# A change to a kernel

A Trainium2 kernel in raw Bass. Each change is traced through the code before it is run; then its result is given, and at the end why.

## The inputs

From the reference program:

~~~python
kernel_name = 'mk_xattn_ffn_d4_seqx_r8_e30cd0'
~~~

The reference program's inputs, by name, type and shape:

~~~text
x: float32 [4, 256, 128]
ctx_1024: float32 [4, 1601, 128]
mask_SxS2_fk1: float32 [256, 1601]
mask_1x1xSxS2_ik0: int32 [1, 1, 256, 1601]
L0_xattn_Wq: float32 [128, 128]
L0_xattn_bq: float32 [128]
L0_xattn_Wk: float32 [128, 128]
L0_xattn_bk: float32 [128]
L0_xattn_Wv: float32 [128, 128]
L0_xattn_bv: float32 [128]
L0_xattn_Wo: float32 [128, 128]
L0_xattn_bo: float32 [128]
L0_ffn_w_gate: float32 [512, 128]
L0_ffn_w_up: float32 [512, 128]
L0_ffn_w_down: float32 [128, 512]
L1_xattn_Wk: float32 [128, 128]
L1_xattn_Wv: float32 [128, 128]
L1_xattn_bv: float32 [128]
L1_xattn_Wq: float32 [128, 128]
L1_xattn_bq: float32 [128]
L1_xattn_Wo: float32 [128, 128]
L1_xattn_bo: float32 [128]
L1_ffn_ln1_w: float32 [128]
L1_ffn_ln1_b: float32 [128]
L1_ffn_w_qkv: float32 [128, 384]
L1_ffn_w_proj: float32 [128, 128]
L1_ffn_ln2_w: float32 [128]
L1_ffn_ln2_b: float32 [128]
L1_ffn_gate_w: float32 [128, 8]
L1_ffn_gate_b: float32 [8]
L1_ffn_w1: float32 [8, 128, 512]
L1_ffn_w2: float32 [8, 512, 128]
L2_xattn_w_q: float32 [128, 1024]
L2_xattn_w_k: float32 [128, 1024]
L2_xattn_w_v: float32 [128, 1024]
L2_xattn_w_o: float32 [1024, 128]
L2_ffn_clip_x: float32 [1]
L2_ffn_clip_down: float32 [1]
L2_ffn_w_gate: float32 [352, 128]
L2_ffn_w_up: float32 [352, 128]
L2_ffn_w_down: float32 [128, 352]
L3_xattn_Wq: float32 [128, 128]
L3_xattn_bq: float32 [128]
L3_xattn_Wk: float32 [128, 128]
L3_xattn_bk: float32 [128]
L3_xattn_Wv: float32 [128, 128]
L3_xattn_bv: float32 [128]
L3_xattn_Wo: float32 [128, 128]
L3_xattn_bo: float32 [128]
L3_ffn_U1: float32 [128, 32]
L3_ffn_V1: float32 [32, 512]
L3_ffn_b1: float32 [512]
L3_ffn_U2: float32 [512, 32]
L3_ffn_V2: float32 [32, 128]
L3_ffn_b2: float32 [128]
~~~

## The kernel

This version passes the check below. Parts that the changes do not touch are left out, as marked.

~~~python
from contextlib import ExitStack
import numpy as np
import concourse.bass as bass
from concourse import mybir
F32 = mybir.dt.float32
BF16 = mybir.dt.bfloat16
I32 = mybir.dt.int32
ALU = mybir.AluOpType
ACT = mybir.ActivationFunctionType
X = mybir.AxisListType.X
P = 128
D = 128
B, S, SC = 4, 256, 1601
TT = B * S // P
KT = (SC + P - 1) // P
SCP = KT * P
HEADS = 16
# ... lines 18 to 24 left out
EXPERTS, HID = 8, 512
VCOLS = 9
TWO_ONES = float(np.array([0x3F803F80], np.uint32).view(np.float32)[0])
MAX_ROW = 96
FF3, RANK = 512, 32
def pipelined(eng, total, unroll, lag, step, peel=1):
# ... lines 31 to 40 left out
    def __init__(self, eng, sem, per_step=0):
        self.eng, self.sem, self.per_step = eng, sem, per_step
# ... lines 43 to 51 left out
        self.nc, self.ctx, self.inp = nc, ctx, inp
# ... lines 53 to 57 left out
        self.ident = self.sb(ctx, "ident", [P, P], F32)
        self.identb = self.sb(ctx, "identb", [P, P], BF16)
        self.ones = self.sb(ctx, "ones", [P, P], F32)
        self.eps = self.sb(ctx, "eps", [P, 1], F32)
        self.bank = [ctx.enter_context(nc.psum_tensor(f"bank{i}", [P, 512], F32)) for i in range(4)]
        self.wide = [ctx.enter_context(nc.psum_tensor(f"wide{i}", [P, 1024], F32)) for i in range(2)]
        self.bank += [w[:, 512 * i:512 * (i + 1)] for w in self.wide for i in range(2)]
    def sb(self, ctx, name, shape, dt):
        return ctx.enter_context(self.nc.sbuf_tensor(name, shape, dt))
    def sem(self, name):
        self.sems.append(self.nc.alloc_semaphore(name=name))
        return self.sems[-1]
# ... lines 70 to 75 left out
    loaded, made = core.sem("start_loaded"), core.sem("start_made")
    with nc.Block() as block:
        @block.sync
        def _(sp):
            sp.dma_start(core.x[:, :, :], core.inp["x"].rearrange("(t p) d -> p t d", p=P)).then_inc(loaded, 16)
            sp.dma_start(core.ident[:, :], core.inp["ident"]).then_inc(loaded, 16)
            sp.wait_ge(loaded, 16 * 2)
        @block.vector
        def _(dve):
            dve.memset(core.ones[:, :], 1.0)
            dve.memset(core.eps[:, :], LN_EPS)
            dve.wait_ge(loaded, 16 * 2)
            dve.tensor_copy(core.identb[:, :], core.ident[:, :]).then_inc(made, 1)
            dve.wait_ge(made, 1)
def layernorm_stage(core, name, src, dst, dstT=None, affine=None, loads=()):
    nc = core.nc
    loaded, affine_in = core.sem(name + "_loaded"), core.sem(name + "_affine_in")
    chain, dev_ready, dev_done = core.sem(name + "_chain"), core.sem(name + "_var"), core.sem(name + "_std")
    normed, turned, copied = core.sem(name + "_normed"), core.sem(name + "_turned"), core.sem(name + "_copied")
# ... lines 95 to 101 left out
        block = ctx.enter_context(nc.Block())
        @block.sync
        def _(sp):
            n = 0
            if affine:
                for i in range(2):
                    sp.dma_start(wb[:, i, :], affine[i].partition_broadcast(P)).then_inc(affine_in, 16)
            for tile, dram in loads:
                sp.dma_start(tile, dram).then_inc(loaded, 16)
                n += 1
            if n:
                sp.wait_ge(loaded, 16 * n)
        @block.scalar
        def _(act):
            act.wait_ge(dev_ready, 1)
            act.activation(std[:, :], var[:, :], ACT.Sqrt).then_inc(dev_done, 1)
            if dstT is not None:
                act.wait_ge(turned, 1)
                act.activation(dstT[:, 0:512], core.bank[0][:, :], ACT.Copy).then_inc(copied, 1)
        @block.tensor
        def _(pe):
            if dstT is not None:
                for t in range(TT):
                    pe.wait_ge(normed, t + 1)
                    ins = pe.transpose(core.bank[t // 4][:, (t % 4) * P:(t % 4 + 1) * P], dst[:, t, :], core.ident[:, :])
                    if t % 4 == 3:
                        ins.then_inc(turned, 1)
# ... lines 129 to 172 left out
    part1, rest, part2, part3 = (core.sem(name + s) for s in ("_part1", "_rest", "_part2", "_part3"))
# ... lines 174 to 185 left out
        block = ctx.enter_context(nc.Block())
# ... lines 187 to 310 left out
def attention_stage(core, name, acc, wo, heads, dh, nk, load_operands, dmas, load_values, scores_rhs, lhs, vtile, mask):
    nc = core.nc
    units, kts = B * heads, (nk + P - 1) // P
    tiles = 2 * units
    UN = 8
    RING = UN // 2
    EXP, TURN, RECIP, PV, OUT, ACC = 1, 3, 3, 4, 5, 6
# ... lines 318 to 322 left out
    lanes = min(P // col_tile, kts)
    loaded = [core.sem(f"{name}_loaded{i}") for i in range(RING)]
    v_loaded = [core.sem(f"{name}_v_loaded{i}") for i in range(RING)]
# ... lines 326 to 328 left out
     acc_done, setup, passed) = (core.sem(f"{name}_{s}") for s in names)
# ... lines 330 to 334 left out
        prT = core.sb(ctx, name + "_prT", [P, 2, kts, P], F32)
        mx = core.sb(ctx, name + "_mx", [P, 2, nch], F32)
        nmx = core.sb(ctx, name + "_nmx", [P, 4], F32)
        tot = core.sb(ctx, name + "_tot", [P, 4], F32)
        rtot = core.sb(ctx, name + "_rtot", [P, 4], F32)
        u_sb = core.sb(ctx, name + "_u", [P, 2, P], F32)
        block = ctx.enter_context(nc.Block())
# ... lines 342 to 345 left out
        def place(u):
            return (u // heads, u % heads) if heads > 1 else (u, 0)
# ... lines 348 to 351 left out
        def _(sp):
            def step(v, k):
                u = RING * v + k
                if not isinstance(v, int) or v > 0:
                    sp.wait_ge(scores_ready, nch * (2 * u - 6))
                load_operands(sp, *place(u), k, loaded[k])
                if not isinstance(v, int) or v > 0:
                    sp.wait_ge(pv_done, 2 * u - 6)
                load_values(sp, *place(u), k, v_loaded[k])
            pipelined(sp, units, RING, 0, step)
# ... lines 362 to 491 left out
def turned_attention_stage(core, name, acc, wo, nk, ring, share, lags, load_operands, dmas, load_values, ks, qs, qx, vs, mask,
                           maskT):
    nc = core.nc
    ROWS, EXP, PV, OUT, ACC = lags
# ... lines 496 to 505 left out
    lanes = min(4, kts)
    per = npc // ng
    o_at, r_at = min(1, ng - 1), min(2, ng - 1)
    loaded = [core.sem(f"{name}_loaded{i}") for i in range(ring // share)]
    v_loaded = [core.sem(f"{name}_v_loaded{i}") for i in range(ring // share)]
# ... lines 511 to 513 left out
     u_out, wo_done, recip_done, acc_done, setup, passed) = (core.sem(f"{name}_{s}") for s in names)
# ... lines 515 to 521 left out
        prT = core.sb(ctx, name + "_prT", [P, 2, kts, S], F32)
        mx = core.sb(ctx, name + "_mx", [P, 2, 2, npc // 2], F32) if mask else None
        nmx = core.sb(ctx, name + "_nmx", [P, 2, 2], F32)
        rest = core.sb(ctx, name + "_rest", [P, 2], F32)
        zero = core.sb(ctx, name + "_zero", [P, 2], F32)
        parts = core.sb(ctx, name + "_parts", [P, 2, 2, 3], BF16)
        rtot = core.sb(ctx, name + "_rtot", [P, 2, 2], F32)
        u_sb = core.sb(ctx, name + "_u", [P, 2, S], F32)
        block = ctx.enter_context(nc.Block())
# ... lines 531 to 534 left out
        def place(v, k, lag):
            u = ring * v + k - lag
            if share == 1:
                return u // HEADS, u % HEADS
            return (k - lag) % B, ring // B * v + (k - lag) // B
        @block.sync
        def _(sp):
            def step(v, k):
                u = ring * v + share * k
                if not isinstance(v, int) or v > 0:
                    sp.wait_ge(turned_ready, ng * (u - ring + share))
                load_operands(sp, *place(v, share * k, 0), k, loaded[k])
                if not isinstance(v, int) or v > 0:
                    sp.wait_ge(pv_done, u - ring + share)
                load_values(sp, *place(v, share * k, 0), k, v_loaded[k])
            pipelined(sp, units // share, ring // share, 0, step)
# ... lines 551 to 721 left out
    spread, mixed, added = core.sem(name + "_spread"), core.sem(name + "_mixed"), core.sem(name + "_added")
# ... lines 723 to 725 left out
        block = ctx.enter_context(nc.Block())
        @block.tensor
        def _(pe):
            pe.wait_ge(spread, 1)
            pe.matmul(core.bank[0][:, 0:D], bvb[:, :], wo_t, start=True, stop=True).then_inc(mixed, 1)
        @block.vector
        def _(dve):
            dve.tensor_scalar(bvb[:, :], core.ones[:, :], bv, None, ALU.mult).then_inc(spread, 1)
            dve.wait_ge(mixed, 1)
            dve.tensor_tensor(row[:, :], core.bank[0][:, 0:D], bo, ALU.add).then_inc(added, 1)
            dve.wait_ge(added, 1)
            dve.tensor_tensor(acc[:, :, :], acc[:, :, :], row[:, :].unsqueeze(1).broadcast_to([P, TT, D]),
                              ALU.add).then_inc(added, 1)
            dve.wait_ge(added, 2)
# ... lines 740 to 759 left out
        block = ctx.enter_context(nc.Block())
# ... lines 761 to 818 left out
            def values(v, k):
                b = 2 * v + k
                first = isinstance(v, int) and b == 0
                pe.wait_ge(ctx_in[k], 16 * (v + 1))
                for kt in range(KT):
                    for c, (at, w) in enumerate(halves):
                        n = kt * nh + c
                        if not (first and n < 2):
                            pe.wait_ge(v_evac, KT * nh * b + n - 1)
                        pe.matmul(vbank[(KT * nh * k + n) % 2][:, 0:w], ctxb[:, k, kt * P:(kt + 1) * P],
                                  wv[:, at:at + w], start=True, stop=True).then_inc(v_ready, 1)
            pipelined(pe, B, 2, 0, values)
        @block.scalar
        def _(act):
            def queries(v, k):
                m = 2 * v + k
                if not isinstance(v, int) or v > 0:
                    act.wait_ge(qk_stored[k], 16 * v)
                for j in range(per):
                    for c in range(2):
                        act.wait_ge(qk_ready, 2 * per * m + 2 * j + c + 1)
                        act.activation(qk[:, k, j, c * 512:(c + 1) * 512], qkbank[c][:, :], ACT.Copy).then_inc(qk_evac, 1)
            over_blocks(act, queries)
        @block.vector
        def _(dve):
            def queries(v, k):
                m = 2 * v + k
                if not isinstance(v, int) or v > 0:
                    dve.wait_ge(qk_ready, 2 * per * (m - 1))
                for c in range(2):
                    dve.wait_ge(q_ready, 2 * m + c + 1)
                    dve.tensor_scalar(qb[:, k, c * 512:(c + 1) * 512], qbank[c][:, :], bq, scale,
                                      ALU.add, ALU.mult).then_inc(q_evac, 1)
            over_blocks(dve, queries)
            def values(v, k):
                b = 2 * v + k
                if not isinstance(v, int) or v > 0:
                    dve.wait_ge(v_stored[k], 16 * v)
                for kt in range(KT):
                    for c, (at, w) in enumerate(halves):
                        n = kt * nh + c
                        dve.wait_ge(v_ready, KT * nh * b + n + 1)
                        dve.tensor_copy(vb[:, k, at // dh:(at + w) // dh, kt * dh:(kt + 1) * dh],
                                        vbank[(KT * nh * k + n) % 2][:, 0:w].rearrange("p (h d) -> p h d", d=dh)
                                        ).then_inc(v_evac, 1)
            pipelined(dve, B, 2, 0, values)
# ... lines 865 to 870 left out
     added) = (core.sem("ffn0_" + s) for s in names)
# ... lines 872 to 890 left out
        block = ctx.enter_context(nc.Block())
# ... lines 892 to 1004 left out
    logits_ready, up_ready, gelu_done, down_ready, added = (core.sem("moe_" + s) for s in names)
# ... lines 1006 to 1014 left out
        block = ctx.enter_context(nc.Block())
# ... lines 1016 to 1021 left out
        def _(sp):
            def step(v, k):
                e = 2 * v + k
                if not isinstance(v, int) or v > 0:
                    sp.wait_ge(down_ready, 2 * (e - 1))
                sp.dma_start(w1b[:, k, :], w1[e]).then_inc(w_in[k], 16)
                sp.dma_start(w2b[:, k, :, :], w2[e]).then_inc(w_in[k], 16)
            pipelined(sp, EXPERTS, 2, 0, step)
# ... lines 1030 to 1057 left out
        def _(act):
            def step(v, k):
                i = 4 * v + k
                for c in range(4):
                    act.wait_ge(up_ready, 4 * i + c + 1)
                    if c == 0 and not early(v, k, 0, 2):
                        act.wait_ge(down_ready, i - 1)
                    act.activation(hid[:, k % 2, c, :], up_bank[c][:, :], ACT.Gelu_apprx_tanh).then_inc(gelu_done, 1)
            pipelined(act, steps, 4, 0, step)
# ... lines 1067 to 1105 left out
        sb = lambda n, shape, dt: core.sb(ctx, "ffn2_" + n, shape, dt)
# ... lines 1107 to 1126 left out
        block = ctx.enter_context(nc.Block())
        bank = core.bank
# ... lines 1129 to 1239 left out
    p_ready, p_out, h_ready, gelu_done, q_ready, q_out, o_ready, biased, added, stored = (core.sem("ffn3_" + s) for s in names)
# ... lines 1241 to 1245 left out
        block = ctx.enter_context(nc.Block())
        bank = core.bank
        half = lambda c: slice(c * 512, (c + 1) * 512)
# ... lines 1249 to 1271 left out
        def _(act):
            for c in range(2):
                for i in range(NC):
                    act.wait_ge(h_ready, NC * c + i + 1)
                    act.activation(hT[:, c, i, :], bank[2 + i][:, :], ACT.Gelu_apprx_tanh, bias=b1[:, i:i + 1]).then_inc(gelu_done, 1)
# ... lines 1277 to 1291 left out
        def _(sp):
            out = core.inp["out"].rearrange("(t p) d -> p t d", p=P)
            for c in range(2):
                sp.wait_ge(added, c + 1)
                sp.dma_start(out[:, 4 * c:4 * c + 4, :], core.x[:, 4 * c:4 * c + 4, :]).then_inc(stored, 16)
            sp.wait_ge(stored, 32)
def small_head_layer(core, name, acc, mask_tile, turned, from_ctx, qkv_w, worep, qk_bias, v_bias, wo_t, bo, late_loads=()):
# ... lines 1299 to 1302 left out
    k_parts = nc.dram_tensor(name + "_k_parts", (nb, HEADS, 3, 8, cols), BF16, kind="Internal").ap()
    q_stack = nc.dram_tensor(name + "_q_stack", (HEADS, 3, 3, 8, B * S), BF16, kind="Internal").ap()
    v_rows = nc.dram_tensor(name + "_v_rows", (nb, P, HEADS, cols // P * VCOLS), F32, kind="Internal").ap()
    STACK = 72
# ... lines 1307 to 1309 left out
    with ExitStack() as ctx:
        half = (share * nk + 1) // 2
        words = [core.sb(ctx, name + n, [P, slots * w], F32) for n, w in (("_ks", half), ("_qs", share * S // 2),
                                                                          ("_qx", share * S // 2))]
        ks, qs, qx = (w[:, :].bitcast(BF16).rearrange("p (s c) -> p s c", s=slots) for w in words)
        vs = core.sb(ctx, name + "_vs", [P, slots, share * kts, VCOLS], F32)
# ... lines 1316 to 1339 left out
        else:
            def cut(tile, k, n, start, size):
# ... lines 1342 to 1347 left out
def quad_attention_stage(core, name, acc, wot, load_operands, load_values, ks, qx, vs, mask, maskT):
    nc = core.nc
    UNITS, QUADS = B * HEADS, B * HEADS // 4
    RING, PRT, V_RING = 6, 6, 3
    TURN = 3
    half = (SC + 1) // 2
    PIECES = [(qt, at, min(half, SC - at)) for qt in range(2) for at in (0, half)]
# ... lines 1355 to 1360 left out
     recip_done, normed, mixed, mixed_out, out_ready, added, setup) = (core.sem(f"{name}_{s}") for s in names)
    loaded = [core.sem(f"{name}_loaded{i}") for i in range(RING)]
    v_loaded = [core.sem(f"{name}_v_loaded{i}") for i in range(V_RING)]
    S_WIDE, W_BANK, U_BANK, R_BANK = core.wide, core.bank[0:2], core.bank[2], core.bank[3]
    LAST = UNITS + TURN + 4
    with ExitStack() as ctx:
        junk = core.sb(ctx, name + "_junk", [P, 2, half], F32)
        prT = core.sb(ctx, name + "_prT", [P, PRT, KT, S], F32)
        mx = core.sb(ctx, name + "_mx", [P, 2, 2, 2, 2], F32)
        nmx = core.sb(ctx, name + "_nmx", [P, 2, 2, 2], F32)
        rest = core.sb(ctx, name + "_rest", [P, 2, 2], F32)
        zero = core.sb(ctx, name + "_zero", [P, 2, 2], F32)
        parts = core.sb(ctx, name + "_parts", [P, 2, 2, 2, 3], BF16)
        u_sb = core.sb(ctx, name + "_u", [P, S], F32)
        rtot = core.sb(ctx, name + "_rtot", [P, 2, 4], F32)
        heads_out = core.sb(ctx, name + "_heads", [P, 2, D], F32)
        outT = core.sb(ctx, name + "_outT", [P, S], F32)
        block = ctx.enter_context(nc.Block())
# ... lines 1379 to 1387 left out
        def _(sp):
            for u in range(UNITS):
                b, h = u // HEADS, u % HEADS
                if u >= RING:
                    sp.wait_ge(turned, NG * (u - RING + 1))
                load_operands(sp, b, h, u % RING, loaded[u % RING])
                if u % 4 == 0:
                    q = u // 4
                    if q >= V_RING:
                        sp.wait_ge(pv_done, q - V_RING + 1)
                    load_values(sp, b, h, q % V_RING, v_loaded[q % V_RING])
        @block.tensor
        def _(pe):
            def score_piece(s, n):
# ... lines 1402 to 1407 left out
                qt, at, w = PIECES[n]
# ... lines 1409 to 1413 left out
            def turned_group(s, g):
# ... lines 1415 to 1423 left out
                for j in range(m):
                    at, keys = (kt + j) * P, min(P, SC - (kt + j) * P)
# ... lines 1426 to 1429 left out
            def rows(s):
# ... lines 1431 to 1443 left out
            def values(s):
# ... lines 1445 to 1460 left out
            def turn_u(s):
                if quad_chunk(s) is None or quad_chunk(s)[1] != len(CHUNKS) - 1:
                    return
                q = quad_chunk(s)[0]
                pe.wait_ge(u_out, q + 1)
                for qt in range(2):
                    ins = pe.transpose(U_BANK[:, S + qt * P:S + (qt + 1) * P], u_sb[:, qt * P:(qt + 1) * P], core.ident[:, :])
                ins.then_inc(u_turned, 1)
            def mix(s):
                b = batch_end(s)
                if b is None:
                    return
                pe.wait_ge(normed, 4 * b + 4)
                p = min((s - 1) // 2, UNITS // 2)
                pe.wait_ge(rows_in, p)
                for qt in range(2):
                    ins = pe.transpose(R_BANK[:, qt * P:(qt + 1) * P], heads_out[:, qt, :], core.ident[:, :])
                ins.then_inc(mixed, 1)
            def output(s):
                b = batch_end(s)
                if b is None:
                    return
                pe.wait_ge(mixed_out, b + 1)
                for qt in range(2):
                    ins = pe.matmul(R_BANK[:, S + qt * P:S + (qt + 1) * P], outT[:, qt * P:(qt + 1) * P], wot,
                                    start=True, stop=True)
                ins.then_inc(out_ready, 1)
# ... lines 1488 to 1505 left out
        def _(act):
            def exponent(s, g):
# ... lines 1508 to 1512 left out
                keys = min(P, SC - kt * P)
# ... lines 1514 to 1520 left out
            for s in range(LAST):
                for g in range(NG):
# ... lines 1523 to 1529 left out
                    if g == 3 and pair_rows(s) is not None:
                        p = pair_rows(s)
                        at = 2 * p % RING
# ... lines 1533 to 1536 left out
                    if g == 3 and batch_end(s) is not None:
                        b = batch_end(s)
                        act.wait_ge(mixed, b + 1)
                        if b > 0:
                            act.wait_ge(out_ready, b)
                        act.activation(outT[:, :], R_BANK[:, 0:S], ACT.Copy).then_inc(mixed_out, 1)
        @block.gpsimd
        def _(pool):
            pool.memset(zero[:, :, :], 0.0).then_inc(cut, 1)
            pool.wait_ge(cut, 1)
            for p in range(UNITS // 2):
                c = p % 2
                high, mid, low = (parts[:, c, :, :, i] for i in range(3))
                pool.wait_ge(max_ready, p + 1)
                if p >= 2:
                    pool.wait_ge(rows_ready, p - 1)
                pool.tensor_tensor(high, nmx[:, c, :, :], zero[:, :, :], ALU.add).then_inc(cut, 1)
                pool.wait_ge(cut, 3 * p + 2)
                pool.tensor_tensor(rest[:, :, :], nmx[:, c, :, :], high, ALU.subtract).then_inc(cut, 1)
                pool.wait_ge(cut, 3 * p + 3)
                pool.tensor_tensor(mid, rest[:, :, :], zero[:, :, :], ALU.add).then_inc(cut, 1)
                pool.wait_ge(cut, 3 * p + 4)
                pool.tensor_tensor(low, rest[:, :, :], mid, ALU.subtract).then_inc(cut_done, 1)
        @block.vector
        def _(dve):
            dve.memset(prT[:, :, KT - 1, :], 0.0).then_inc(setup, 1)
            dve.memset(U_BANK[:, 0:S], 0.0).then_inc(setup, 1)
            def maximum(s, n):
# ... lines 1565 to 1567 left out
                qt, at, w = PIECES[n]
                dve.wait_ge(scored, 4 * s + n + 1)
                if e == 0 and n == 0 and p >= 2:
                    dve.wait_ge(max_ready, p - 1)
                dve.tensor_tensor_reduce(junk[:, n % 2, 0:w], S_WIDE[n % 2][:, 0:w], mask(qt, at, w), 1.0, LOWEST, ALU.add, ALU.max,
                                         mx[:, p % 2, qt, e, n % 2:n % 2 + 1]).then_inc(drained, 1)
                if e == 1 and n == 3:
                    dve.wait_ge(drained, 4 * s + 4)
                    if p >= 2:
                        dve.wait_ge(cut_done, p - 1)
                    dve.tensor_reduce(nmx[:, p % 2, :, :], mx[:, p % 2, :, :, :], X, ALU.max, negate=True).then_inc(max_ready, 1)
            def normalise(s):
# ... lines 1580 to 1582 left out
                lanes = U_BANK[:, S:2 * S].rearrange("p (t j c) -> p t j c", t=2, j=4)
                dve.wait_ge(u_turned, q + 1)
                if q % 4 == 0 and q > 0:
                    dve.wait_ge(mixed, q // 4)
                dve.reciprocal(rtot[:, :, :], lanes[:, :, :, 8]).then_inc(recip_done, 1)
                dve.wait_ge(recip_done, q + 1)
                out = heads_out[:, :, q % 4 * 32:(q % 4 + 1) * 32].rearrange("p t (j d) -> p t j d", j=4)
                dve.tensor_tensor(out, lanes[:, :, :, 0:8], rtot[:, :, :].unsqueeze(3).broadcast_to([P, 2, 4, 8]),
                                  ALU.mult).then_inc(normed, 1)
            for s in range(LAST):
# ... lines 1593 to 1597 left out
                if batch_end(s) is not None:
                    b = batch_end(s)
                    tiles = acc[:, 2 * b:2 * b + 2, :]
                    dve.wait_ge(out_ready, b + 1)
                    dve.tensor_tensor(tiles, tiles, R_BANK[:, S:2 * S].rearrange("p (t d) -> p t d", t=2),
                                      ALU.add).then_inc(added, 1)
            dve.wait_ge(added, B)
def masked_head_layer(core, name, acc, mask, maskT, qkv_w, qk_bias, v_bias, wot, bo):
    nc = core.nc
    k_parts = nc.dram_tensor(name + "_k_parts", (B, HEADS, 3, 8, SCP), BF16, kind="Internal").ap()
    q_stack = nc.dram_tensor(name + "_q_stack", (HEADS, 3, 3, 8, B * S), BF16, kind="Internal").ap()
    v_rows = nc.dram_tensor(name + "_v_rows", (B, P, HEADS, KT * VCOLS), F32, kind="Internal").ap()
    STACK, RING, V_RING = 72, 6, 3
    half = (SC + 1) // 2
    with ExitStack() as ctx:
        k_words = core.sb(ctx, name + "_ks", [P, RING * half], F32)
        q_words = core.sb(ctx, name + "_qx", [P, RING * S // 2], F32)
        ks = k_words[:, :].bitcast(BF16).rearrange("p (s c) -> p s c", s=RING)
        qx = q_words[:, :].bitcast(BF16).rearrange("p (s c) -> p s c", s=RING)
        vs = core.sb(ctx, name + "_vs", [P, V_RING, 4, KT * VCOLS], F32)
        def clear(pool, sem):
            spans = k_words[:, :].rearrange("p (r e c) -> p r e c", e=2, c=half)
            fills = [(k_words[64:P, :], 0.0), (spans[MAX_ROW:MAX_ROW + 6, :, 1, :], TWO_ONES),
                     (spans[MAX_ROW:MAX_ROW + 3, :, 1, :], 0.0), (spans[MAX_ROW:MAX_ROW + 3, :, 0, :], TWO_ONES),
                     (q_words[64:P, :], 0.0)]
            for n, (block, value) in enumerate(fills):
                pool.memset(block, value).then_inc(sem, 1)
                pool.wait_ge(sem, n + 1)
        split_project_stage(core, name + "_proj", qkv_w, qk_bias, 8.0 ** -0.5, True, k_parts, q_stack, v_rows, clear, [])
        bias_stage(core, name + "_bias", acc, v_bias, wot, bo)
        def load(sp, b, h, k, sem):
            keys = k_parts[b, h, :, :, 0:SC].rearrange("i d c -> (i d) c").unsqueeze(0).broadcast_to([3, 24, SC])
            sp.dma_start(ks[0:STACK, k, 0:SC], keys).then_inc(sem, 16)
            sp.dma_start(qx[0:STACK, k, :], q_stack[h, :, :, :, b * S:(b + 1) * S].rearrange("j i d c -> (j i d) c")).then_inc(sem, 16)
# ... lines 1632 to 1637 stand in the diff
    per = heads // blocks
    qk = nc.dram_tensor(name + "_qk", (blocks, P, per, B * S), F32, kind="Internal").ap()
    v_rows = nc.dram_tensor(name + "_v_rows", (B, P, heads, KT * dh), F32, kind="Internal").ap()
    wide_project_stage(core, name + "_proj", heads, dh, wq_blocks, wk_blocks, bq, float(dh) ** -0.5, wv, qk, v_rows)
    with ExitStack() as ctx:
        qs = core.sb(ctx, name + "_qs", [P, 4, S], F32)
        vs = core.sb(ctx, name + "_vs", [P, 4, KT, dh], F32)
        def load(sp, b, h, k, sem):
            m, j = (h // per, h % per) if per > 1 else (h, 0)
            sp.dma_start(qs[:, k, :], qk[m, :, j, bass.ds(b * S, S)]).then_inc(sem, 16)
        def load_values(sp, b, h, k, sem):
            sp.dma_start(vs[:, k, :, :], v_rows[b, :, h, :].rearrange("p (t d) -> p t d", d=dh)).then_inc(sem, 16)
        attention_stage(core, name + "_attn", acc, worep, heads, dh, SC, load, 1, load_values,
                        lambda k, b, at, w: core.ctxT[:, b, at:at + w],
                        lambda k, qt: qs[:, k, qt * P:(qt + 1) * P],
                        lambda k, kt: vs[:, k, kt, :], zeros)
def pair_layer(core, name, acc, wq, wk, wv, wo):
    nc = core.nc
    DH, GROUPS = 64, B * HEADS // 2
    STEPS, SPARE = 2 * GROUPS, KT * P - SC
    RING = core.bank[0:3]
    U_BANK, S_WIDE = core.bank[3], core.wide
    SLOTS = ("T0", "T1", "X0", "T2", "T3", "X1", "O", "T4", "T5", "X2", "T6", "X3")
    BY_ACT = {0, 1, 2, 3, 4, 7, 8, 10}
    names = ("scored", "drained", "max_ready", "exp_done", "item_ready", "freed_by_act", "freed_by_dve", "pv_done",
             "u_out", "recip_done", "added", "cleared")
    (scored, drained, max_ready, exp_done, item_ready, freed_by_act, freed_by_dve, pv_done, u_out, recip_done, added,
     cleared) = (core.sem(f"{name}_{s}") for s in names)
    def has(s, k):
        kind = SLOTS[k][0]
# ... lines 1668 to 1679 left out
    PIECES = [(0, 1024), (1024, SC - 1024)]
    def score_count(s, p, h):
        return 4 * s + 2 * p + h + 1
    with ExitStack() as ctx:
# ... lines 1684 to 1687 left out
        prT = core.sb(ctx, name + "_prT", [P, 2 * KT, P], F32)
        u_sb = core.sb(ctx, name + "_u", [P, 2, P], F32)
        zeros = core.sb(ctx, name + "_zeros", [P, 1024], F32)
        mx = core.sb(ctx, name + "_mx", [P, 2, 2, 2], F32)
        nmx = core.sb(ctx, name + "_nmx", [P, 2, 2], F32)
        tot = core.sb(ctx, name + "_tot", [P, 4, 2], F32)
        rtot = core.sb(ctx, name + "_rtot", [P, 2, 2], F32)
        block = ctx.enter_context(nc.Block())
        def place(s):
            g = s // 2
            return g // 8, g % 8, g % 2, s % 2
# ... lines 1699 to 1701 left out
        def _(pe):
            def bank_free(s, k):
# ... lines 1704 to 1710 left out
                if SLOTS[j] == "O":
                    pe.wait_ge(added, 2 * (before - 2) + 2)
# ... lines 1713 to 1716 left out
            def scores(s, p):
                _, _, slot, qt = place(s)
# ... lines 1719 to 1721 left out
                at, width = PIECES[p]
                for c in range(0, width, 512):
                    w = min(512, width - c)
                    for h in range(2):
                        if c == 0 and score_count(s, p, h) > 2:
                            pe.wait_ge(drained, score_count(s, p, h) - 2)
                        rows = slice(DH * h, DH * (h + 1))
# ... lines 1729 to 1760 left out
            def emit(s, k):
                if not has(s, k):
                    return
                kind, i = SLOTS[k][0], int(SLOTS[k][1:] or 0)
# ... lines 1765 to 1776 left out
            def values(s):
# ... lines 1778 to 1804 left out
        def take(eng, copy, scaled, s, k, freed):
            if not has(s, k):
                return
            kind, i = SLOTS[k][0], int(SLOTS[k][1:] or 0)
# ... lines 1809 to 1824 left out
        def _(act):
            copy = lambda out, src: act.activation(out, src, ACT.Copy)
            for s in range(-2, STEPS + 2):
                for k in (0, 1, 2, 3, 4, 7, 8, 10):
                    take(act, copy, None, s, k, freed_by_act)
                if 0 <= s < STEPS:
                    act.wait_ge(max_ready, s + 1)
                    for h in range(2):
                        if h == 0 and s >= 4:
                            act.wait_ge(recip_done, s - 3)
                        act.activation(sc[:, s % 2, h, 0:SC], sc[:, s % 2, h, 0:SC], ACT.Exp, bias=nmx[:, s % 2, h:h + 1],
                                       scale=1.0, accum_out=tot[:, s % 4, h:h + 1]).then_inc(exp_done, 1)
        @block.vector
        def _(dve):
# ... lines 1839 to 1842 left out
            def drain(s, p):
                at, w = PIECES[p]
                for h in range(2):
                    if p == 0 and h == 0 and s >= 2:
                        dve.wait_ge(item_ready, made[s - 1, 10])
                    dve.wait_ge(scored, score_count(s, p, h))
                    dve.tensor_tensor_reduce(sc[:, s % 2, h, at:at + w], S_WIDE[h][:, 0:w], zeros[:, 0:w], 1.0, LOWEST,
                                             ALU.add, ALU.max, mx[:, s % 2, h, p:p + 1]).then_inc(drained, 1)
            for s in range(-2, STEPS + 2):
                if 0 <= s < STEPS:
                    drain(s, 0)
                if 2 <= s <= STEPS + 1:
                    t = s - 2
                    dve.wait_ge(pv_done, t + 1)
                    dve.tensor_copy(u_sb[:, t % 2, :], U_BANK[:, 0:P]).then_inc(u_out, 1)
                take(dve, dve.tensor_copy, scaled, s, 5, freed_by_dve)
                if 2 <= s <= STEPS + 1:
                    t = s - 2
                    b, _, _, qt = place(t)
                    tile = acc[:, 2 * b + qt, :]
                    dve.wait_ge(exp_done, 2 * t + 2)
                    dve.reciprocal(rtot[:, t % 2, :], tot[:, t % 4, :]).then_inc(recip_done, 1)
                    dve.wait_ge(recip_done, t + 1)
                    dve.wait_ge(item_ready, made[s, 6])
                    dve.scalar_tensor_tensor(tile, U_BANK[:, P:2 * P], rtot[:, t % 2, 0:1], tile, ALU.mult,
                                             ALU.add).then_inc(added, 1)
                    dve.wait_ge(added, 2 * t + 1)
                    dve.scalar_tensor_tensor(tile, RING[6 % 3][:, 0:P], rtot[:, t % 2, 1:2], tile, ALU.mult,
                                             ALU.add).then_inc(added, 1)
                if 0 <= s < STEPS:
                    drain(s, 1)
                    dve.wait_ge(drained, score_count(s, 1, 1))
                    dve.tensor_reduce(nmx[:, s % 2, :], mx[:, s % 2, :, :], X, ALU.max, negate=True).then_inc(max_ready, 1)
                take(dve, dve.tensor_copy, scaled, s, 9, freed_by_dve)
                take(dve, dve.tensor_copy, scaled, s, 11, freed_by_dve)
            dve.wait_ge(added, 2 * STEPS)
# ... lines 1879 to 1882 left out
        def _(dve):
            dve.memset(tile, 0.0).then_inc(done, 1)
            dve.wait_ge(done, 1)
def build(nc, inp):
    with ExitStack() as top:
        core = Core(nc, top, inp)
        start_stage(core)
        with ExitStack() as ctx:
            sb = lambda n, shape, dt=F32: core.sb(ctx, n, shape, dt)
            w, worep, wot = sb("a0_w", [P, 3, D]), sb("a0_worep", [P, HEADS, D + 1]), sb("a0_wot", [P, D])
# ... lines 1893 to 1901 left out
                def _(dve):
                    dve.tensor_scalar(mask[:, :, :], mask[:, :, :], -1e9, None, ALU.mult).then_inc(scaled, 1)
                    dve.wait_ge(scaled, 1)
# ... lines 1905 to 1913 left out
        with ExitStack() as ctx:
            sb = lambda n, shape, dt=F32: core.sb(ctx, n, shape, dt)
            wv, wot, cols, bo = sb("a1_wv", [P, D]), sb("a1_wot", [P, 1, D]), sb("a1_cols", [P, 2]), sb("a1_bo", [P, D])
            zeros = sb("a1_zeros", [P, 512])
            layernorm_stage(core, "ln1a", core.x, core.xn, core.xnT, loads=[
                (wv[:, :], inp["a1_wv"]), (wot[:, 0, :], inp["a1_wot"]), (cols[:, :], inp["a1_cols"]),
                (bo[:, :], inp["a1_bo"].partition_broadcast(P))])
            zero_mask_stage(core, "a1_zeroed", zeros[:, :])
            bias_stage(core, "a1_bias", core.x, cols[:, 1:2], wot[:, 0, :], bo[:, :])
            wide_head_layer(core, "a1", core.x, 1, D, [inp["a1_wq"]], [inp["a1_wk"].unsqueeze(1)],
                            cols[:, 0:1], wv, wot, lambda qt, at, n: zeros[:, 0:n])
        core.end_layer()
        with ExitStack() as ctx:
            sb = lambda n, shape, dt=F32: core.sb(ctx, n, shape, dt)
            y = sb("f1_y", [P, TT, D])
# ... lines 1929 to 1940 stand in the diff
                (rank[:, :], inp["rank"].partition_broadcast(P))])
            moe_stage(core, y, core.xnT, inp["e1_w1"], inp["e1_w2"], gw[:, :], gb[:, :], rank[:, :])
        core.end_layer()
        with ExitStack() as ctx:
            sb = lambda n, shape, dt=F32: core.sb(ctx, n, shape, dt)
            wq, wk, wv = (sb("a2_" + n, [P, HEADS * 64]) for n in ("wq", "wk", "wv"))
            wo = sb("a2_wo", [P, HEADS // 2, D])
            layernorm_stage(core, "ln2a", core.x, core.xn, core.xnT, loads=[
                (wq[:, :], inp["a2_wq"]), (wk[:, :], inp["a2_wk"]), (wv[:, :], inp["a2_wv"]), (wo[:, :, :], inp["a2_wo"])])
            pair_layer(core, "a2", core.x, wq, wk, wv, wo)
        core.end_layer()
        with ExitStack() as ctx:
            sb = lambda n, shape, dt=F32: core.sb(ctx, n, shape, dt)
# ... lines 1954 to 1960 left out
        with ExitStack() as ctx:
            sb = lambda n, shape, dt=F32: core.sb(ctx, n, shape, dt)
            w, wot = sb("a3_w", [P, 3, D]), sb("a3_wot", [P, D])
# ... lines 1964 to 1976 left out
                    def _(dve):
                        dve.tensor_scalar(mask[:, :, :], seen[:, :, :], 0.0, MASKED, ALU.is_equal,
                                          ALU.mult).then_inc(scaled3, 1)
                        dve.tensor_scalar(maskT[:, :, :], seenT[:, :, :], 0.0, MASKED, ALU.is_equal,
                                          ALU.mult).then_inc(scaled3, 1)
                        dve.wait_ge(scaled3, 2)
# ... lines 1983 to 1993 left out
def lay_out(inputs):
# ... lines 1995 to 2004 left out
    def replicate(wo_rows, dh, sums=0):
        H = wo_rows.shape[0] // dh
        tile = max(dh, 32)
        out = np.zeros((P, H, D + sums), np.float32)
        for j in range(P // tile):
            if sums:
                out[j * tile + dh, :, D] = 1.0
            out[j * tile:j * tile + dh, :, :D] = wo_rows.reshape(H, dh, D).transpose(1, 0, 2)
        return out
    for n, pre in (("a0", "L0_xattn_"), ("a3", "L3_xattn_")):
        a[n + "_w"] = np.stack([g[pre + k].T for k in ("Wq", "Wk", "Wv")], 1)
        if n == "a0":
            a[n + "_worep"] = replicate(g[pre + "Wo"].T, 8, 1)
        a[n + "_wot"] = g[pre + "Wo"].T
        a[n + "_cols"] = np.stack([g[pre + k] for k in ("bq", "bk", "bv")], 1)
        a[n + "_bo"] = g[pre + "bo"]
    a["f0_w"] = np.stack([g["L0_ffn_w_gate"].T, g["L0_ffn_w_up"].T,
                          g["L0_ffn_w_down"].T.reshape(4, P, D).transpose(1, 0, 2).reshape(P, FF0)], 1)
    a["a1_wq"], a["a1_wk"], a["a1_wv"] = g["L1_xattn_Wq"].T, g["L1_xattn_Wk"], g["L1_xattn_Wv"].T
# ... lines 2024 to 2030 stand in the diff
    a["e1_w1"] = g["L1_ffn_w1"]
    a["e1_w2"] = g["L1_ffn_w2"].reshape(EXPERTS, 4, P, D).transpose(0, 2, 1, 3)
    a["a2_wq"], a["a2_wk"], a["a2_wv"] = g["L2_xattn_w_q"], g["L2_xattn_w_k"], g["L2_xattn_w_v"]
    a["a2_wo"] = g["L2_xattn_w_o"].reshape(HEADS // 2, P, D).transpose(1, 0, 2)
    gu = np.ones((2, 3 * P, D), np.float32)
    gu[0, :FF2], gu[1, :FF2] = g["L2_ffn_w_gate"], g["L2_ffn_w_up"]
    a["f2_wgu"] = gu.reshape(6, P, D).transpose(1, 0, 2)
    a["f2_wdn"] = g["L2_ffn_w_down"]
    a["f2_clip_x"], a["f2_clip_down"] = g["L2_ffn_clip_x"], g["L2_ffn_clip_down"]
    a["f3_u1"], a["f3_v1"] = g["L3_ffn_U1"], g["L3_ffn_V1"]
    a["f3_b1"] = g["L3_ffn_b1"].reshape(4, P).T
    a["f3_u2"] = g["L3_ffn_U2"].reshape(4, P, RANK).transpose(1, 0, 2)
    a["f3_v2"], a["f3_b2"] = g["L3_ffn_V2"], g["L3_ffn_b2"]
    return {k: np.ascontiguousarray(v) for k, v in a.items()}
def kernel(**inputs):
# ... lines 2046 to 2049 left out
    inp = {n: nc.dram_tensor("in_" + n, a.shape, mybir.dt.from_np(a.dtype), kind="ExternalInput").ap()
           for n, a in arrays.items()}
    inp["out"] = nc.dram_tensor("out_x", (B * S, D), F32, kind="ExternalOutput").ap()
# ... lines 2053 to 2055 left out
~~~

## The check

Each version is built for the chip and then run in the instruction-level simulator with its race detector on. The run must end, and the outputs must be finite and agree with the reference within bounds. A version can fail by a data race, a semaphore race, a deadlock, NaN or inf, wrong values, a read of memory that it has not written, or a refusal by the build. The simulator fills memory that was never written with NaN and refuses most reads of bytes that still belong to an earlier tile. The race detector takes semaphore waits and drains, with what follows from them, as order. Queue order serves between TensorE's matmuls and transposes, except in the row-tile case below; on another engine it does not order a compute instruction's write after an earlier compute instruction's read, whatever the distance. It also counts as data races, when nothing orders them, two engines on one PSUM bank and 32-partition quadrant, reads included; two matmuls from different row tiles of one tiling mode into one bank and quadrant; and two Pool instructions in which different Q7 cores both read or both write the same 16 partitions, the cores being counted from each operand's start partition. A wait on an engine's compute instruction covers its earlier compute instructions. Most reads of SBUF or PSUM bytes last written under another tensor's name are refused, padding included.

## Change 1, to the kernel above

~~~diff
--- before.py
+++ after.py
@@ -1632,6 +1632,220 @@
         def load_values(sp, b, h, k, sem):
             sp.dma_start(vs[:, k, :, :], v_rows[b, :, h:h + 4, :]).then_inc(sem, 16)
         quad_attention_stage(core, name + "_attn", acc, wot, load, load_values, ks, qx, vs, mask, maskT)
+def self_attention_layer(core, name, acc, qkv_w, zeros, wot):
+    nc = core.nc
+    UNITS, PAIRS, QUADS = B * HEADS, B * HEADS // 2, B * HEADS // 4
+    PER_BATCH, KTS = HEADS // 2, S // P
+    STACK, ROWS_AT, TURN, PV, OUT = 72, 2, 3, 6, 7
+    LAST = PER_BATCH * (B - 1) + 16
+    k_parts = nc.dram_tensor(name + "_k_parts", (1, HEADS, 3, 8, B * S), BF16, kind="Internal").ap()
+    q_stack = nc.dram_tensor(name + "_q_stack", (HEADS, 3, 3, 8, B * S), BF16, kind="Internal").ap()
+    v_rows = nc.dram_tensor(name + "_v_rows", (1, P, HEADS, B * KTS * VCOLS), F32, kind="Internal").ap()
+    names = ("scored", "max_ready", "cut", "cut_done", "rows_ready", "rows_in", "turned", "exp_done", "pv_done",
+             "u_out", "u_turned", "recip_done", "normed", "mixed", "mixed_out", "out_ready", "added", "setup")
+    with ExitStack() as ctx:
+        k_words = core.sb(ctx, name + "_ks", [P, HEADS * B * S // 2], F32)
+        q_words = core.sb(ctx, name + "_qx", [P, HEADS * B * S // 2], F32)
+        ks = k_words[:, :].bitcast(BF16).rearrange("p (h c) -> p h c", h=HEADS)
+        qx = q_words[:, :].bitcast(BF16).rearrange("p (h c) -> p h c", h=HEADS)
+        vs = core.sb(ctx, name + "_vs", [P, HEADS, B * KTS * VCOLS], F32)
+        half = B * S // 2
+        pads = [(words[STACK:MAX_ROW + 6, :].rearrange("p (h e c) -> p h e c", e=2, c=half)[:, :, e, :],
+                 core.inp["m1_pad"][i, :, e, :].unsqueeze(1).broadcast_to([MAX_ROW + 6 - STACK, HEADS // 2, half]))
+                for i, words in enumerate((k_words, q_words)) for e in range(2)]
+        split_project_stage(core, name + "_proj", qkv_w, zeros, 8.0 ** -0.5, False, k_parts, q_stack, v_rows,
+                            lambda pool, sem: None, pads)
+        (scored, max_ready, cut, cut_done, rows_ready, rows_in, turned, exp_done, pv_done, u_out, u_turned,
+         recip_done, normed, mixed, mixed_out, out_ready, added, setup) = (core.sem(f"{name}_{s}") for s in names)
+        loaded = [core.sem(f"{name}_loaded{i}") for i in range(PER_BATCH)]
+        v_loaded = core.sem(name + "_v_loaded")
+        S_WIDE, W_BANK, U_BANK, R_BANK = core.wide, core.bank[0:2], core.bank[2], core.bank[3]
+        prT = core.sb(ctx, name + "_prT", [P, 8, KTS, S], F32)
+        nmx = core.sb(ctx, name + "_nmx", [P, 2, 2, 2], F32)
+        rest = core.sb(ctx, name + "_rest", [P, 2, 2], F32)
+        zero = core.sb(ctx, name + "_zero", [P, 2, 2], F32)
+        parts = core.sb(ctx, name + "_parts", [P, 2, 2, 2, 3], BF16)
+        u_sb = core.sb(ctx, name + "_u", [P, S], F32)
+        rtot = core.sb(ctx, name + "_rtot", [P, 2, 4], F32)
+        heads_out = core.sb(ctx, name + "_heads", [P, 2, D], F32)
+        outT = core.sb(ctx, name + "_outT", [P, S], F32)
+        block = ctx.enter_context(nc.Block())
+        def place(p):
+            return p // PER_BATCH, 2 * (p % PER_BATCH)
+        def quad_at(t, lag):
+            q = (t - lag) // 2
+            return q if t >= lag and (t - lag) % 2 == 0 and q < QUADS else None
+        def batch_at(t, lag):
+            b = (t - lag) // PER_BATCH
+            return b if t >= lag and (t - lag) % PER_BATCH == 0 and b < B else None
+        @block.sync
+        def _(sp):
+            for i in range(PER_BATCH):
+                for h in (2 * i, 2 * i + 1):
+                    keys = k_parts[0, h, :, :, :].rearrange("i d c -> (i d) c").unsqueeze(0).broadcast_to([3, 24, B * S])
+                    sp.dma_start(ks[0:STACK, h, :], keys).then_inc(loaded[i], 16)
+                    sp.dma_start(qx[0:STACK, h, :], q_stack[h, :, :, :, :].rearrange("j i d c -> (j i d) c")).then_inc(loaded[i], 16)
+                if i == 0:
+                    sp.dma_start(vs[:, :, :], v_rows[0, :, :, :]).then_inc(v_loaded, 16)
+            sp.wait_ge(v_loaded, 16)
+        @block.tensor
+        def _(pe):
+            def scores(p):
+                b, h = place(p)
+                if p < PER_BATCH:
+                    pe.wait_ge(loaded[p], 64)
+                if p >= 2:
+                    pe.wait_ge(max_ready, p - 1)
+                for e in range(2):
+                    for qt in range(2):
+                        at = (2 * e + qt) * S
+                        ins = pe.matmul(S_WIDE[p % 2][:, at:at + S], qx[0:STACK, h + e, b * S + qt * P:b * S + (qt + 1) * P],
+                                        ks[0:STACK, h + e, b * S:(b + 1) * S], start=True, stop=True)
+                ins.then_inc(scored, 1)
+            def rows(t, p):
+                pe.wait_ge(cut_done, p + 1)
+                if p > 0:
+                    pe.wait_ge(rows_in, p)
+                if t >= 15:
+                    pe.wait_ge(added, min((t - 15) // PER_BATCH + 1, B))
+                for qt in range(2):
+                    ins = pe.matmul(R_BANK[MAX_ROW:MAX_ROW + 6, qt * P:(qt + 1) * P],
+                                    parts[:, p % 2, qt, :, :].rearrange("p e i -> p (e i)"), core.identb[:, :],
+                                    start=True, stop=True)
+                ins.then_inc(rows_ready, 1)
+            def turned_scores(p):
+                b, h = place(p)
+                pe.wait_ge(rows_in, p + 1)
+                for e in range(2):
+                    if p > 0:
+                        pe.wait_ge(exp_done, 2 * (p - 1) + e + 1)
+                    for kt in range(KTS):
+                        at = b * S + kt * P
+                        ins = pe.matmul(W_BANK[e][:, kt * S:(kt + 1) * S], ks[0:MAX_ROW + 6, h + e, at:at + P],
+                                        qx[0:MAX_ROW + 6, h + e, b * S:(b + 1) * S], start=True, stop=True)
+                    ins.then_inc(turned, 1)
+            def values(q):
+                b, h = place(2 * q)
+                if q == 0:
+                    pe.wait_ge(setup, 1)
+                    pe.wait_ge(v_loaded, 16)
+                else:
+                    pe.wait_ge(normed, q)
+                pe.wait_ge(exp_done, 4 * q + 4)
+                for kt in range(KTS):
+                    for j in range(4):
+                        ins = pe.matmul(U_BANK[32 * j:32 * j + VCOLS, 0:S],
+                                        vs[:, h + j, (KTS * b + kt) * VCOLS:(KTS * b + kt + 1) * VCOLS],
+                                        prT[:, (4 * q + j) % 8, kt, :], start=(kt == 0), stop=(kt == KTS - 1))
+                ins.then_inc(pv_done, 1)
+            def turn_u(q):
+                pe.wait_ge(u_out, q + 1)
+                for qt in range(2):
+                    ins = pe.transpose(U_BANK[:, S + qt * P:S + (qt + 1) * P], u_sb[:, qt * P:(qt + 1) * P], core.ident[:, :])
+                ins.then_inc(u_turned, 1)
+            def mix(t, b):
+                pe.wait_ge(normed, 4 * b + 4)
+                pe.wait_ge(rows_in, min(t - ROWS_AT, PAIRS - 1) + 1)
+                for qt in range(2):
+                    ins = pe.transpose(R_BANK[:, qt * P:(qt + 1) * P], heads_out[:, qt, :], core.ident[:, :])
+                ins.then_inc(mixed, 1)
+            def output(b):
+                pe.wait_ge(mixed_out, b + 1)
+                for qt in range(2):
+                    ins = pe.matmul(R_BANK[:, S + qt * P:S + (qt + 1) * P], outT[:, qt * P:(qt + 1) * P], wot,
+                                    start=True, stop=True)
+                ins.then_inc(out_ready, 1)
+            for t in range(LAST):
+                if t < PAIRS:
+                    scores(t)
+                if batch_at(t, 15) is not None:
+                    output(batch_at(t, 15))
+                if 0 <= t - ROWS_AT < PAIRS:
+                    rows(t, t - ROWS_AT)
+                if quad_at(t, PV) is not None:
+                    values(quad_at(t, PV))
+                if 0 <= t - TURN < PAIRS:
+                    turned_scores(t - TURN)
+                if quad_at(t, OUT) is not None:
+                    turn_u(quad_at(t, OUT))
+                if batch_at(t, 14) is not None:
+                    mix(t, batch_at(t, 14))
+        @block.scalar
+        def _(act):
+            for t in range(LAST):
+                if 0 <= t - ROWS_AT < PAIRS:
+                    p = t - ROWS_AT
+                    b, h = place(p)
+                    act.wait_ge(rows_ready, p + 1)
+                    act.activation(qx[MAX_ROW:MAX_ROW + 6, h:h + 2, b * S:(b + 1) * S],
+                                   R_BANK[MAX_ROW:MAX_ROW + 6, 0:S].unsqueeze(1).broadcast_to([6, 2, S]),
+                                   ACT.Copy).then_inc(rows_in, 1)
+                if quad_at(t, PV) is not None:
+                    q = quad_at(t, PV)
+                    act.wait_ge(pv_done, q + 1)
+                    if q > 0:
+                        act.wait_ge(u_turned, q)
+                    act.activation(u_sb[:, :], U_BANK[:, 0:S], ACT.Copy).then_inc(u_out, 1)
+                if 0 <= t - TURN < PAIRS:
+                    p = t - TURN
+                    for e in range(2):
+                        if e == 0 and p >= 4:
+                            act.wait_ge(pv_done, p // 2 - 1)
+                        act.wait_ge(turned, 2 * p + e + 1)
+                        act.activation(prT[:, (2 * p + e) % 8, :, :], W_BANK[e][:, :].rearrange("p (t q) -> p t q", q=S),
+                                       ACT.Exp).then_inc(exp_done, 1)
+                if batch_at(t, 14) is not None:
+                    b = batch_at(t, 14)
+                    act.wait_ge(mixed, b + 1)
+                    if b > 0:
+                        act.wait_ge(out_ready, b)
+                    act.activation(outT[:, :], R_BANK[:, 0:S], ACT.Copy).then_inc(mixed_out, 1)
+        @block.gpsimd
+        def _(pool):
+            pool.memset(zero[:, :, :], 0.0).then_inc(cut, 1)
+            pool.wait_ge(cut, 1)
+            for p in range(PAIRS):
+                c = p % 2
+                high, mid, low = (parts[:, c, :, :, i] for i in range(3))
+                pool.wait_ge(max_ready, p + 1)
+                if p >= 2:
+                    pool.wait_ge(rows_ready, p - 1)
+                pool.tensor_tensor(high, nmx[:, c, :, :], zero[:, :, :], ALU.add).then_inc(cut, 1)
+                pool.wait_ge(cut, 3 * p + 2)
+                pool.tensor_tensor(rest[:, :, :], nmx[:, c, :, :], high, ALU.subtract).then_inc(cut, 1)
+                pool.wait_ge(cut, 3 * p + 3)
+                pool.tensor_tensor(mid, rest[:, :, :], zero[:, :, :], ALU.add).then_inc(cut, 1)
+                pool.wait_ge(cut, 3 * p + 4)
+                pool.tensor_tensor(low, rest[:, :, :], mid, ALU.subtract).then_inc(cut_done, 1)
+        @block.vector
+        def _(dve):
+            dve.memset(U_BANK[:, 0:S], 0.0).then_inc(setup, 1)
+            for t in range(LAST):
+                if t < PAIRS:
+                    dve.wait_ge(scored, t + 1)
+                    if t >= 2:
+                        dve.wait_ge(cut_done, t - 1)
+                    dve.tensor_reduce(nmx[:, t % 2, :, :].rearrange("p t e -> p e t"),
+                                      S_WIDE[t % 2][:, :].rearrange("p (e t c) -> p e t c", e=2, t=2), X, ALU.max,
+                                      negate=True).then_inc(max_ready, 1)
+                if batch_at(t, 15) is not None:
+                    b = batch_at(t, 15)
+                    tiles = acc[:, 2 * b:2 * b + 2, :]
+                    dve.wait_ge(out_ready, b + 1)
+                    dve.tensor_tensor(tiles, tiles, R_BANK[:, S:2 * S].rearrange("p (t d) -> p t d", t=2),
+                                      ALU.add).then_inc(added, 1)
+                if quad_at(t, OUT) is not None:
+                    q = quad_at(t, OUT)
+                    lanes = U_BANK[:, S:2 * S].rearrange("p (t j c) -> p t j c", t=2, j=4)
+                    dve.wait_ge(u_turned, q + 1)
+                    if q % 4 == 0 and q > 0:
+                        dve.wait_ge(mixed, q // 4)
+                    dve.reciprocal(rtot[:, :, :], lanes[:, :, :, 8]).then_inc(recip_done, 1)
+                    dve.wait_ge(recip_done, q + 1)
+                    out = heads_out[:, :, q % 4 * 32:(q % 4 + 1) * 32].rearrange("p t (j d) -> p t j d", j=4)
+                    dve.tensor_tensor(out, lanes[:, :, :, 0:8], rtot[:, :, :].unsqueeze(3).broadcast_to([P, 2, 4, 8]),
+                                      ALU.mult).then_inc(normed, 1)
+            dve.wait_ge(added, B)
 def wide_head_layer(core, name, acc, heads, dh, wq_blocks, wk_blocks, bq, wv, worep, zeros):
     nc = core.nc
     blocks = heads * dh // P
@@ -1929,12 +2143,11 @@
             layernorm_stage(core, "ln1f", core.x, y)
             with ExitStack() as inner:
                 sbi = lambda n, shape, dt=F32: core.sb(inner, n, shape, dt)
-                w, worep, zeros = sbi("m1_w", [P, 3, D]), sbi("m1_worep", [P, HEADS, D + 1]), sbi("m1_zeros", [P, 512])
+                w, wot, zeros = sbi("m1_w", [P, 3, D]), sbi("m1_wot", [P, D]), sbi("m1_zeros", [P, 512])
                 layernorm_stage(core, "ln1s", y, core.xn, core.xnT, affine=(inp["ln1_w"], inp["ln1_b"]), loads=[
-                    (w[:, :, :], inp["m1_w"]), (worep[:, :, :], inp["m1_worep"])])
+                    (w[:, :, :], inp["m1_w"]), (wot[:, :], inp["m1_wot"])])
                 zero_mask_stage(core, "m1_zeroed", zeros[:, :])
-                small_head_layer(core, "m1", y, None, (None,), False,
-                                 w, worep, zeros, None, None, None)
+                self_attention_layer(core, "m1", y, w, zeros, wot[:, :])
             gw, gb, rank = sb("e1_gw", [P, EXPERTS]), sb("e1_gb", [P, EXPERTS]), sb("e1_rank", [P, EXPERTS])
             layernorm_stage(core, "ln1e", y, core.xn, core.xnT, affine=(inp["ln2_w"], inp["ln2_b"]), loads=[
                 (gw[:, :], inp["e1_gw"]), (gb[:, :], inp["e1_gb"].partition_broadcast(P)),
@@ -2024,7 +2237,9 @@
     a["a1_wot"], a["a1_bo"] = g["L1_xattn_Wo"].T, g["L1_xattn_bo"]
     a["a1_cols"] = np.stack([g["L1_xattn_bq"], g["L1_xattn_bv"]], 1)
     a["m1_w"] = g["L1_ffn_w_qkv"].reshape(D, 3, D)
-    a["m1_worep"] = replicate(g["L1_ffn_w_proj"], 8, 1)
+    a["m1_wot"] = g["L1_ffn_w_proj"]
+    a["m1_pad"] = np.zeros((2, MAX_ROW + 6 - 72, 2, B * S // 2), np.float32)
+    a["m1_pad"][0, 24:27, 0], a["m1_pad"][0, 27:30, 1] = TWO_ONES, TWO_ONES
     for k in ("ln1_w", "ln1_b", "ln2_w", "ln2_b"):
         a[k] = g["L1_ffn_" + k]
     a["e1_gw"], a["e1_gb"] = g["L1_ffn_gate_w"], g["L1_ffn_gate_b"]
~~~

### Trace

1. The diff, hunk by hunk.
   - New `self_attention_layer`: DRAM `_k_parts`, `_q_stack`, `_v_rows`. SBUF `k_words`, `q_words` (32 KiB per partition each), `vs`, `prT` (8 slots), `nmx`, `rest`, `zero`, `parts`, `u_sb`, `rtot`, `heads_out`, `outT`. PSUM `core.wide`, banks 0 to 3. 18 named semaphores, 8 `loaded`, one `v_loaded`.
   - `build`: `m1_worep` becomes `m1_wot`, and the call is replaced.
   - `lay_out`: `m1_wot` and `m1_pad` (2, 30, 2, 512).

2. Constants. UNITS = 64, PAIRS = 32, QUADS = 16, PER_BATCH = 8, KTS = 2, LAST = 8*3+16 = 40. The last quad q=15 is turned at t = 30+7 = 37, `mix` of b=3 runs at t=38 and `output` at t=39, so the loop reaches all of them. Quad 4b+3 is turned at 8b+13, before `mix` at 8b+14.

3. Who writes each row of `ks` and `qx` that `turned_scores` reads (0:102)? Rows 0:72 come from the `loaded` DMAs: four per pair, waited as `loaded[p], 64`, with i equal to p, for heads 2i and 2i+1. Pairs 8 to 31 use the same heads at other columns, already loaded. Rows 72:102 come from `pads`: 8 head pairs * 2 * 512 words = 8192, the row width; the source broadcasts to [30, 8, 512]. `m1_pad[0, 24:27, 0]` is rows 96:99 of even heads, and `27:30, 1` is rows 99:102 of odd heads, as `clear` of the masked layer sets by memset. Rows 72:96 are zero on both sides. The names `ks` and `k_words` are one tensor. `split_project_stage` and how it issues and waits for its list are left out; `[]` stands in that argument in the masked call, and no printed line shows a fault there.

4. Does the score layout agree with the maxima? PE writes `at = (2*e+qt)*S` into `S_WIDE[p%2]`: 0, 256, 512, 768, two outputs to a bank, none crossing. DVE reads "(e t c)" and writes `nmx[..]` viewed "p t e -> p e t", so [qt, e] holds the negated maximum. `parts[:, c, qt, e, i]` is flattened as (e i), giving six columns, and the matmul with `identb` lands them at partitions 96:102. Rows 96 to 98 are head e=0, matching the ones. The subtraction reaches the right head.

5. Pool counts. The memset makes `cut` 1; p=0 gives 2, 3, 4 and p=1 gives 5, 6, 7, matching 3p+2, 3p+3, 3p+4. Could `rest` of p=1 be written while `low` of p=0 reads it? The wait on `cut` 5 is on a later Pool instruction and covers `low`. `parts[c]` is rewritten after `rows_ready >= p-1`, so rows(p-2) has read it. `nmx` slot t%2 is rewritten after `cut_done >= t-1`, which is pair t-2. All Pool operands start at partition 0. Closed.

6. `S_WIDE[p%2]`: scores(p) waits `max_ready >= p-1`, the reduction of p-2. `W_BANK[e]`: `turned_scores(p)` waits `exp_done >= 2(p-1)+e+1`, exactly the earlier Exp on that bank. Two start=True outputs share the bank, but nothing accumulates, so the zero-region clearing (the Trainium skill, PSUM — Partial Sum Buffer, says only bits are cleared and the data stay) loses nothing.

7. `prT`: the slot of pair p, head e is (2p+e)%8. Values(q) reads (4q+j)%8 after `exp_done >= 4q+4`, both pairs complete. Exp of p=4 waits `pv_done >= 1`, quad 0; p=6 waits 2, quad 1; p=31 waits 14, quad 13, which holds pairs 26 and 27. Pair 27 is the former user of the slots. Odd p=5 overwrites pair 1, also quad 0. Correct.

8. `U_BANK` has three engines. Values(0) waits `setup`; values(q) waits `normed >= q`. That follows turn_u(q-1), which follows ACT's `u_out`, so no engine is left on the bank. turn_u(q) waits `u_out >= q+1`, so ACT's read is over. DVE waits `u_turned >= q+1`. The four groups in `values` lie in separate quadrants, each started at kt=0 and added to at kt=1; the skill's PSUM page holds such groups independent. The memset supplies the rows beyond 9 that ACT reads.
   `u_sb` is rewritten after `u_turned >= q`. `rtot` is rewritten after `u_turned >= q+1`, which goes back through values(q) to `normed >= q`. So the earlier multiply is finished.

9. `R_BANK` is the busiest. Suspicion: can `rows` meet DVE's accumulation into `acc`, which reads columns 256:512 in the same bank and quadrant?
   - t=14: rows(12) waits `rows_in >= 12`; ACT copies it. `mix(0)` waits `normed >= 4` and `rows_in >= min(12,31)+1 = 13`. Copy 12 is over before mix writes.
   - ACT copies to `outT`, `mixed_out` 1.
   - t=15: `output(0)` waits `mixed_out >= 1`, then rows(13) waits `added >= (0)//8+1 = 1`. DVE has finished reading before rows writes.
   - t=23 asks 2, t=31 asks 3. The last rows is at t=33.
   - t=38: `mix(3)` asks `rows_in >= 32`; `added` 3 was already awaited at t=31. No further rows meet t=39.
   No two engines remain on that bank unordered.

10. Could that added wait deadlock? At t=15 DVE needs `scored` 16, issued by PE before `output`, and `cut_done` 14, from rows(11) and `max_ready` 14, both earlier. It then does the accumulation before normalise(4). normalise(4) waits `mixed >= 1`, given at t=14. PE's turned_scores(t-3) needs ACT's rows copy of t-1; ACT then needs only PE work of t-1 or earlier. `mix` at t=14 needs ACT's first item of t=14, whose predecessors are Exp items of t=13. values at t=2q+6 needs normalise(q-1) of DVE's t=2q+5, whose turn_u is at PE's t=2q+5. The waits always point backward in this order, so no cycle appears.

11. `heads_out`: q%4==0 waits `mixed >= q//4`, so the transpose of the previous batch has read it. `outT` waits `out_ready >= b`. `mix` waits `normed >= 4b+4`. Head order: q%4*32 + 8j is head 4(q%4)+j, and `h = 2*(2q%8)` agrees. `wot` is `w_proj`, and `outT.T @ wot` is the projection. The former `replicate` took the same rows. `vs` index KTS*b+kt is the token tile.

12. ACT writes `qx[96:102, h:h+2, batch b]` once per pair; every reader waits `rows_in >= p+1`, and scores reads only rows 0:72. No conflict. ACT's start partition is 96 with 6 rows, and no DVE operation takes two inputs from PSUM. The DMAs touch DRAM and SBUF only, and no Pool operand lies in PSUM.

13. Space: 2*32768 + 4608 (`vs`) + 16384 (`prT`) plus about 6 KiB of small tiles is near 91 KiB. The masked layer's `prT` alone is 6*13*256*4 = 79872 bytes, beside its masks. The total with the projection's own tiles cannot be formed from the printed lines. The old call's keys, values and scale interface agree in shape: `v_rows` 4*2*9 = 72 = cols//P*VCOLS for 1024 columns.

14. Weighing. No fault is found. The riskiest new access is `rows` writing `R_BANK` beside DVE's accumulation, closed by `pe.wait_ge(added, min((t - 15) // PER_BATCH + 1, B))`. The remaining doubt is the unseen projection stage receiving `pads` and an empty `clear`, and its space. The forecast is a pass.

Verdict before the run: it passes the check (chance of passing: 83 in 100).

### Result

The version passed the check. It also gave the right result on a Trainium2 chip.

## Why change 1 passed

A near version deadlocked:

~~~text
DeadlockException: Deadlock detected!
simulate(): machine quiescent with 14 timeline(s) still parked — deadlock:
  Core 0: DVE waits for PE, PE waits for DVE.
  The program has branches, so an instruction said to be still to come may never run.
  Core 0: DVE is stuck at I-6096 (EventSemaphore, just before kernel.py:1837): m1_u_turned (Sem151) is 4 and must be >= 5. PE I-4992 (Matmult, kernel.py:1744) would add 1, but comes 8 instructions after I-4981, where PE is stuck; 11 more instructions would add to it.
  Core 0: PE is stuck at I-4981 (Matmult, kernel.py:1712): m1_added (Sem157) is 0 and must be >= 1. DVE I-6101 (TensorTensor, kernel.py:1846) would add 1, but comes 3 instru
~~~

From that version to this one:

~~~diff
--- before.py
+++ after.py
@@ -1829,4 +1829,10 @@
                                       S_WIDE[t % 2][:, :].rearrange("p (e t c) -> p e t c", e=2, t=2), X, ALU.max,
                                       negate=True).then_inc(max_ready, 1)
+                if batch_at(t, 15) is not None:
+                    b = batch_at(t, 15)
+                    tiles = acc[:, 2 * b:2 * b + 2, :]
+                    dve.wait_ge(out_ready, b + 1)
+                    dve.tensor_tensor(tiles, tiles, R_BANK[:, S:2 * S].rearrange("p (t d) -> p t d", t=2),
+                                      ALU.add).then_inc(added, 1)
                 if quad_at(t, OUT) is not None:
                     q = quad_at(t, OUT)
@@ -1840,10 +1846,4 @@
                     dve.tensor_tensor(out, lanes[:, :, :, 0:8], rtot[:, :, :].unsqueeze(3).broadcast_to([P, 2, 4, 8]),
                                       ALU.mult).then_inc(normed, 1)
-                if batch_at(t, 15) is not None:
-                    b = batch_at(t, 15)
-                    tiles = acc[:, 2 * b:2 * b + 2, :]
-                    dve.wait_ge(out_ready, b + 1)
-                    dve.tensor_tensor(tiles, tiles, R_BANK[:, S:2 * S].rearrange("p (t d) -> p t d", t=2),
-                                      ALU.add).then_inc(added, 1)
             dve.wait_ge(added, B)
 def wide_head_layer(core, name, acc, heads, dh, wq_blocks, wk_blocks, bq, wv, worep, zeros):
~~~

The easiest break is the loop between `rows` and DVE's residual add at t=15. On PE, `output(0)` comes first. `rows(15, 13)` then waits for `added` to reach min((15-15)//8+1, 4) = 1, and `turn_u(4)` follows later in the same trip. On DVE, normalising quad 4, also at t=15, waits `u_turned` >= 5, which only `turn_u(4)` gives. So DVE must add before it normalises.

The passing code does: the `if batch_at(t, 15) is not None:` block stands ahead of `if quad_at(t, OUT) is not None:`. Its own wait, `out_ready, b + 1`, is met by `output`, which PE issues before the blocking `rows`.

The near version had that block after the normalisation. Its message names the cycle: DVE is parked with `m1_u_turned` 4, needing 5. PE is parked at I-4981 with `m1_added` 0, needing 1. DVE I-6101, the add, is still to come, and so is PE I-4992. Trips t=23 and t=31 have the same shape (not run separately).

The deciding rule comes from the code and the message: each engine's queue is in order, so a wait must not stand before the increment that frees it. The `added` wait itself keeps PE off the bank DVE reads. The version also gave the right result on the chip.

The trace in hindsight. Step 10 decided it: it saw that DVE "then does the accumulation before normalise(4)", exactly the order the near version lacked. Step 14 names the `added` wait as the closing line, but the near version has that wait as well; the placement is what step 10 supplies.

One step is false. Step 13 has "about 6 KiB of small tiles" and "near 91 KiB": the small tiles come to 3216 bytes, and 65536 + 4608 + 16384 + 3216 = 89744 bytes, about 87.6 KiB.

Steps 3 and 13 rested partly on the left-out projection stage. The pass settles, for this kernel, that the pads, the empty `clear` and the space hold.

To carry over. When one engine's work is guarded by a semaphore raised by a block on another engine, check in the same loop trip that this block does not stand behind a wait that only the guarded engine's later instructions can meet.
